# A change to a kernel

A Trainium2 kernel in raw Bass. Each change is traced through the code before it is run; then its result is given, and at the end why.

## The inputs

From the reference program:

~~~python
kernel_name = 'mk_xattn_seq_d1_seqx_r2_51e4e8'
~~~

The reference program's inputs, by name, type and shape:

~~~text
x: float32 [4, 2048, 640]
ctx_768: float32 [4, 154, 384]
L0_xattn_Wq: float32 [640, 640]
L0_xattn_Wk: float32 [384, 640]
L0_xattn_Wv: float32 [384, 640]
L0_xattn_Wq_ca: float32 [4, 640]
L0_xattn_Wk_ca: float32 [384, 640]
L0_xattn_Wv_ca: float32 [384, 640]
L0_xattn_Wout: float32 [640, 640]
L0_xattn_b_out: float32 [640]
~~~

## The kernel

This version passes the check below. Parts that the changes do not touch are left out, as marked.

~~~python
from contextlib import ExitStack
import numpy as np
import concourse.bass as bass
from concourse import mybir
F32 = mybir.dt.float32
F32R = mybir.dt.float32r
ACT = mybir.ActivationFunctionType
ALU = mybir.AluOpType
AX_X = mybir.AxisListType.X
B, S, HID = 4, 2048, 640
HEADS, DH = 8, 80
CAD, TOK, CTX = 384, 4, 154
KEYS = CTX - TOK
SCALE = float(DH) ** -0.5
P = 128
KT = HID // P
CT = CAD // P
CHUNK = 512
CHUNKS = S // CHUNK
ST = CHUNK // P
NST = S // P
VW = DH + 1
REM = KEYS - P
GRP = 4
KR = 120
# ... lines 26 to 29 left out
V_SHARED = [n for n in range(VT_HALF) if len(V_HEADS[n]) == 2]
ENC_W = max(KR * n % KEYS for n in range(VT_HALF)) + KR
HT = HEADS * TOK
# ... lines 33 to 36 left out
WIN = max(int(ROW_OF[CHUNK * i + CHUNK - 1]) - WIN0[i] + 1 for i in range(CHUNKS))
TILE_HEADS = [[h for h in range(HEADS) if h * DH < (j + 1) * P and (h + 1) * DH > j * P] for j in range(KT)]
PAIRS = [(j, h) for j in range(KT) for h in TILE_HEADS[j]]
PAIR_AT = {jh: n for n, jh in enumerate(PAIRS)}
BANK_HEADS = [[0, 1, 2], [3, 4, 5], [6, 7]]
def score_runs():
    runs = []
    for bank, heads in enumerate(BANK_HEADS):
        for j in range(KT):
            own = [h for h in TILE_HEADS[j] if h in heads]
            if own:
                runs.append((bank, j, own[0], len(own)))
    return runs
RUNS = score_runs()
SLOTS = S // P
def turns():
    order = []
    for s in range(SLOTS):
        c, t = divmod(s, ST)
# ... lines 56 to 64 stand in the diff
        order += [("o", s, 0), ("o", s, 1)]
    used, copied, use, bank = [0, 0], [0, 0], {}, 1
    for name in order:
        bank = name[2] if name[0] == "o" else 1 - bank
        use[name] = (bank, used[bank], copied[bank])
        used[bank] += 1
        copied[bank] += name[0] != "o"
# ... lines 72 to 81 left out
GX = CHUNKS * KT
# ... lines 83 to 85 left out
XT_STORES = [sum(m % XT_RING == n for m in range(KT, GX)) for n in range(XT_RING)]
XT_NTH = [sum(k % XT_RING == m % XT_RING for k in range(KT, m + 1)) for m in range(GX)]
Q0_MM = 3 * KT
RUNG = 16
DIFF = TOK - 1
YW = HEADS * DIFF
GYW = YW + TOK
SW = GYW + 1
PHASES, GROUPS = 2, 4
UNITS = CHUNKS * CT * GROUPS
# ... lines 96 to 114 stand in the diff
        order.append(("x", m))
        if m > KT and m % KT == 2:
            order.append(("g", m // KT - 1))
    return order + [("g", CHUNKS - 1)]
PIECES = turned_pieces()
E_W = GROUPS * CAD
def constants():
    ident = np.eye(P, dtype=np.float32)
    head_of = np.zeros((P, KT, HEADS), np.float32)
# ... lines 124 to 130 left out
    rem_of = np.zeros((KR, len(V_SHARED), 2), np.float32)
# ... lines 132 to 139 left out
class Steps:
    def __init__(self, eng, sem, rounds, per_round):
        self.eng, self.sem, self.base, self.per_round, self.n = eng, sem, rounds * per_round, per_round, 0
    def done(self, instruction):
        instruction.then_inc(self.sem, 1)
        self.n += 1
        self.eng.wait_ge(self.sem, self.base + self.n)
    def close(self):
        assert self.n == self.per_round, (self.n, self.per_round)
def cross_attention(nc, x, ctx, Wq, Wk, Wv, Wq_ca, Wk_ca, Wv_ca, Wout, b_out,
                    c_ident, c_head_of, c_block_of, c_pick, c_rem_of, c_last_row, c_hi_lo, c_spread, out):
    with ExitStack() as stack:
        def sb(name, shape, dt=F32):
            return stack.enter_context(nc.sbuf_tensor(name, shape, dt))
        def sem(name):
            return stack.enter_context(nc.semaphore(name))
# ... lines 156 to 160 left out
        wo_h, wo_l = sb("wo_h", [P, KT, HID], F32R), sb("wo_l", [P, KT, HID], F32R)
        vw2_b = sb("vw2_b", [3 * HT + 2, HID], F32R)
        vw2_all = nc.dram_tensor("vw2_all", (3, B * HT, HID), F32, kind="Internal").ap()
        gyw_b = sb("gyw_b", [P, len(PAIRS), GYW])
        gyw_all = nc.dram_tensor("gyw_all", (B, P, len(PAIRS) * GYW), F32, kind="Internal").ap()
        xc = sb("xc", [P, 2 * ST, HID])
        xt_h, xt_l = sb("xt_h", [P, KT, CHUNK], F32R), sb("xt_l", [P, KT, CHUNK], F32R)
        xt_raw = xt_l[:, :, :].bitcast(F32)
        xt_all = nc.dram_tensor("xt_all", (B * CHUNKS, P, KT * CHUNK), F32, kind="Internal").ap()
        y_all = sb("y_all", [P, NST, HEADS, SW + 3])
        y_flat = y_all[:, :, :, :].rearrange("p s h n -> p (s h n)")
        wk = y_flat[:, 0:CT * HID].rearrange("p (k n) -> p k n", k=CT)
        wv = y_flat[:, CT * HID:2 * CT * HID].rearrange("p (k n) -> p k n", k=CT)
        ca_rows4 = sb("ca_rows4", [TOK, CAD])
        ctx_in = sb("ctx_in", [P, 2, CAD])
        ca_hl = sb("ca_hl", [P, 2, CT, TOK])
# ... lines 177 to 183 stand in the diff
        z_norm = sb("z_norm", [WIN, CHUNKS * GROUPS, YW])
        s2_diff = sb("s2_diff", [WIN, 2, CHUNKS, YW])
        s2 = sb("s2", [WIN, CHUNKS, HT])
        s2_max = sb("s2_max", [WIN, CHUNKS * HEADS])
        p2 = sb("p2", [WIN, CHUNKS, HT])
        p2_rep = sb("p2_rep", [WIN, CHUNKS, 3, HT])
        p2_chunk = sb("p2_chunk", [WIN, 3 * HT])
        pick = sb("pick", [WIN, CHUNK])
        p2_rows = sb("p2_rows", [3 * HT + 2, 2, CHUNK], F32R)
        keys_h, keys_l = sb("keys_h", [P, len(PAIRS), KEYS], F32R), sb("keys_l", [P, len(PAIRS), KEYS], F32R)
        v_all = sb("v_all", [KR, 2, VT_HALF, 2, VW])
        qt_h, qt_l = sb("qt_h", [P, KT, CHUNK], F32R), sb("qt_l", [P, KT, CHUNK], F32R)
        neg_max = sb("neg_max", [P, 2, HEADS])
        o_rec = sb("o_rec", [P, HEADS])
        ot = sb("ot", [P, 2, 2, HID], F32R)
# ... lines 199 to 209 left out
        probs = work[:, at:at + HEADS * KEYS]
# ... lines 211 to 231 left out
        ps_t = stack.enter_context(nc.psum_tensor("ps_t", [P, 2, 512], F32))
        ps_s = stack.enter_context(nc.psum_tensor("ps_s", [P, 3, 512], F32))
        ps_w = stack.enter_context(nc.psum_tensor("ps_w", [P, 3, 512], F32))
# ... lines 235 to 257 left out
        max_full, max_free, cst_max, ca_full, ca_ready = (
            sem("max_full"), sem("max_free"), sem("cst_max"), sem("ca_full"), sem("ca_ready"))
# ... lines 260 to 263 left out
        s2_ready, e2_ready, p2_ready = sem("s2_ready"), sem("e2_ready"), sem("p2_ready")
        pick_in, p2c_ready = sem("pick_in"), sem("p2c_ready")
        vw2_out, vw2_in, t_high = sem("vw2_out"), sem("vw2_in"), sem("t_high")
        t_full, t_free = [sem("t_full0"), sem("t_full1")], [sem("t_free0"), sem("t_free1")]
        s_full, nmax_ready, p_ready = sem("s_full"), sem("nmax_ready"), sem("p_ready")
        ov_full, on_ready, ot_high, ot_low, y_full, ya_ready, y_ready = (
            sem("ov_full"), sem("on_ready"), sem("ot_high"), sem("ot_low"), sem("y_full"),
# ... lines 271 to 277 left out
        def bank_of(use):
            return T_USE[use][0]
        def filled(b, use):
            return b * T_USED[T_USE[use][0]] + T_USE[use][1] + 1
# ... lines 282 to 285 left out
        piece_bank = {piece: ps_t[:, n % 2, :] for n, piece in enumerate(PIECES)}
# ... lines 287 to 289 left out
        z_banks = [ps_s[0:WIN, 0, :], ps_w[0:WIN, 0, :]]
        def gy(bank):
            return ps_w[:, bank, 0:2 * HEADS * GYW].rearrange("p (t h n) -> p t h n", t=2, h=HEADS)
        def v_psum(n):
            wide = 2 * len(V_HEADS[n]) * DH
            bank = {1: ps_w[:, 0, :], 2: ps_w[:, 1, :], 3: ps_s[:, 2, :]}.get(n, ps_t[:, 1, :])
# ... lines 296 to 305 stand in the diff
            sp.dma_start(stage_w, Wq.rearrange("(k p) n -> p k n", p=P)).then_inc(su_wq_in, 16)
            sp.dma_start(wk, Wk_ca.rearrange("(k p) n -> p k n", p=P)).then_inc(su_in, 16)
            sp.dma_start(wv, Wv_ca.rearrange("(k p) n -> p k n", p=P)).then_inc(su_in, 16)
            sp.wait_ge(kv2_ready, 1)
            sp.dma_start(stage_w, Wout.rearrange("(k p) n -> p k n", p=P)).then_inc(su_wout_in, 16)
            sp.wait_ge(gyw_out, 16)
            for b in range(B):
# ... lines 313 to 318 left out
                sp.dma_start(ctx_in[0:REM, 1, :],
                             ctx[bass.ds(b, 1), P:KEYS, :].rearrange("a p n -> p (a n)")).then_inc(kv_in, 16)
                sp.dma_start(ca_rows4[:, :],
                             ctx[bass.ds(b, 1), KEYS:CTX, :].rearrange("a p n -> p (a n)")).then_inc(kv_in, 16)
# ... lines 323 to 325 left out
                sp.wait_ge(y_ready, START + b * NST)
# ... lines 327 to 329 left out
                for i in range(CHUNKS):
                    if i:
                        for kt in range(KT):
                            m = i * KT + kt
                            sp.wait_ge(xt_copied, b * GX + m + 1)
                            sp.dma_start(xt_all[bass.ds(b * CHUNKS + i, 1), :, kt * CHUNK:(kt + 1) * CHUNK].rearrange(
                                "a p n -> p (a n)"), xt[:, m % XT_RING, :]).then_inc(xt_stored[m % XT_RING], 16)
                    sp.wait_ge(gx_turned, b * GX + (i + 1) * KT)
# ... lines 338 to 341 left out
                def load_pick(c):
                    use = ("gather", c - 1)
                    sp.wait_ge(t_full[bank_of(use)], filled(b, use))
# ... lines 345 to 349 left out
                for c in range(1, CHUNKS):
# ... lines 351 to 356 left out
                    else:
                        use = ("q", c - 1, KT - 1)
                        sp.wait_ge(t_full[bank_of(use)], filled(b, use))
                    load_xt(c)
                    if c > 1:
                        sp.wait_ge(y_ready, START + b * SLOTS + (c - 1) * ST)
# ... lines 363 to 366 left out
        def _(pe):
# ... lines 368 to 417 left out
            for b in range(B):
                pe.wait_ge(kv_in, 16 * KV_LOADS * (b + 1))
                pe.wait_ge(y_ready, START + b * NST)
# ... lines 421 to 437 left out
                for n in V_ORDER:
                    if n == 1:
                        pe.wait_ge(ca_base_ready, PHASES * (b + 1))
# ... lines 441 to 445 left out
                def products(i, kt):
                    pe.wait_ge(xt_copied, b * GX + i * KT + kt + 1)
# ... lines 448 to 457 left out
                def piece_free(piece):
                    n = PIECES.index(piece)
                    if n >= 2:
                        kind, old = PIECES[n - 2]
                        if kind == "x":
                            pe.wait_ge(xt_copied, b * GX + old + 1)
                        else:
                            pe.wait_ge(g_ready, b * CHUNKS + old + 1)
                def turn_g(i):
                    pe.wait_ge(g_split, b * CHUNKS + i + 1)
                    piece_free(("g", i))
                    for t in range(ST):
                        last = turned(piece_bank[("g", i)][:, t * P:(t + 1) * P], gst[:, t, :, :].rearrange("p h k -> p (h k)"))
                    last.then_inc(gt_full, 1)
                def max_unit(u):
                    phase, q, ct, r, bank = unit(u)
                    if u >= M_BANKS:
                        pe.wait_ge(max_free, b * PHASES * UNITS + u - M_BANKS + 1)
                    else:
# ... lines 477 to 483 stand in the diff
                       True).then_inc(max_full, 1)
                def max_units(first, n):
                    for u in range(first, first + n):
                        max_unit(u)
                def queries0(n, count):
                    for n in range(n, min(n + count, KT * Q0_MM)):
                        j, r = divmod(n, Q0_MM)
                        kt, part = divmod(r, 3)
                        if r == 0 and j == 3:
                            pe.wait_ge(y_copied, 2 * CHUNKS * (b + 1))
                        elif r == 0 and j:
                            pe.wait_ge(q0_free, b * KT + min(j, 3))
                        if j == 0 and part == 0:
                            pe.wait_ge(xt_ready, b * CHUNKS * KT + kt + 1)
                        cols = slice(j * P, (j + 1) * P)
                        last = mm(q0_banks[j], (wq_h, wq_h, wq_l)[part][:, kt, cols], (xt_h, xt_l, xt_h)[part][:, kt, :],
# ... lines 500 to 506 stand in the diff
                        if kt == 0:
                            pe.wait_ge(xc_in[i % 2], 16 * (b * XC_LOADS + i // 2 + 1))
                        if m == 1:
# ... lines 510 to 532 stand in the diff
                        last = turned(ps_s[:, T_BANK, c * P:(c + 1) * P], cst[:, c, a, :])
                    last.then_inc(ca_full, 1)
                def scores(a, st):
                    if st == 0:
                        pe.wait_ge(ca_ready, b * PHASES + a + 1)
                        if a == 0:
                            pe.wait_ge(q0_free, b * KT + 4)
                            pe.wait_ge(g_ready, CHUNKS * (b + 1))
                    for p in range(2):
                        k = (a * NST + st) * 2 + p
                        if k >= 2:
                            pe.wait_ge(w_ready, b * PHASES * NST * 2 + k - 1)
                        for r in (2 * p, 2 * p + 1):
                            rows = slice(32 * r, 32 * r + 32)
                            last = mm(score_banks[p][:, r % 2, :], g[rows, st * P:(st + 1) * P], ca_mat[rows, a, :], True, True)
                        last.then_inc(sc_full, 1)
                def weigh(a, st):
                    n = a * NST + st
                    pe.wait_ge(w_ready, b * PHASES * NST * 2 + n * 2 + 2)
# ... lines 552 to 554 left out
                    if st == 0 and a:
                        pe.wait_ge(ssum_ready, b * PHASES + a)
# ... lines 557 to 560 left out
                def turn_z(a):
                    pe.wait_ge(ssum_ready, b * PHASES + a + 1)
                    if a == 0:
                        pe.wait_ge(p_ready, b * SLOTS + 1)
                    if a:
                        pe.wait_ge(w_ready, (b + 1) * PHASES * NST * 2)
# ... lines 567 to 569 left out
                tile0, chunk0 = b * SLOTS, b * CHUNKS
                def queries(c):
                    pe.wait_ge(ot_low, tile0 + c * ST - 1)
                    for j in range(KT):
                        use = ("q", c, j)
                        if j == 0:
                            pe.wait_ge(t_free[bank_of(use)], before(b, use))
                            pe.wait_ge(t_free[1 - bank_of(use)], before(b, ("q", c, 1)))
                        elif j > 1:
                            pe.wait_ge(t_free[bank_of(use)], before(b, use))
# ... lines 580 to 585 left out
                        last.then_inc(t_full[bank_of(use)], 1)
                def gather(c):
                    use = ("gather", c)
                    pe.wait_ge(pick_in, 16 * (chunk0 + c + 1))
                    pe.wait_ge(p2c_ready, chunk0 + c + 1)
                    pe.wait_ge(t_free[bank_of(use)], before(b, use))
                    mm(ps_t[0:3 * HT, bank_of(use), :], p2_chunk[:, :], pick[:, :], True, True).then_inc(t_full[bank_of(use)], 1)
                def tile_scores(s, banks=(0, 1, 2)):
                    c, t = divmod(s, ST)
                    if s and banks[0] == 0:
                        pe.wait_ge(p_ready, tile0 + s)
                    if s == 1 and banks[0] == 0:
                        pe.wait_ge(z_done, PHASES * b + 1)
                    seen = None
                    for bank, j, h0, hs in RUNS:
                        if bank not in banks:
                            continue
                        if s == 0 and bank < 2:
                            pe.wait_ge(max_free, b * PHASES * UNITS + PHASES * UNITS - 2 + bank)
                        elif s == 0:
                            pe.wait_ge(ca_ready, (b + 1) * PHASES)
                        elif t == 0:
                            pe.wait_ge(t_free[bank_of(("q", c, j))], copied(b, ("q", c, j)))
                        c0 = (h0 - BANK_HEADS[bank][0]) * KEYS
                        at = PAIR_AT[(j, h0)]
                        rows = slice(t * P, (t + 1) * P)
                        last = mm3(ps_s[:, bank, c0:c0 + hs * KEYS], qt_h[:, j, rows], qt_l[:, j, rows],
                                   keys_h[:, at:at + hs, :].rearrange("p h k -> p (h k)"),
                                   keys_l[:, at:at + hs, :].rearrange("p h k -> p (h k)"), bank != seen, True)
                        seen = bank
                    if banks[-1] == 2:
                        last.then_inc(s_full, 1)
                def turn_weights(s, parts):
                    if parts[0] == 0:
                        if s:
                            pe.wait_ge(ot_low, tile0 + s)
                        pe.wait_ge(p_ready, tile0 + s + 1)
                    for part in parts:
                        use = ("p", s, part)
                        bank = bank_of(use)
                        pe.wait_ge(t_free[bank], before(b, use))
# ... lines 627 to 629 left out
                        last.then_inc(t_full[bank], 1)
                def values(s):
                    banks = (2, 0)
                    for n in range(VT):
                        r, m = divmod(n, VT_HALF)
                        if n % GRP == 0:
                            use = ("p", s, n // GRP)
                            pe.wait_ge(t_free[bank_of(use)], copied(b, use))
                        if n == VT_HALF:
                            pe.wait_ge(ya_ready, START + tile0 + s)
                            if s == 0:
                                pe.wait_ge(z_done, PHASES * (b + 1))
# ... lines 642 to 646 left out
                def turn_o(s):
                    pe.wait_ge(on_ready, tile0 + s + 1)
                    for bank in range(2):
                        pe.wait_ge(t_free[bank], before(b, ("o", s, bank)))
                    for j in range(KT):
                        last = turned(ps_t_flat[:, j * P:(j + 1) * P], o_norm[:, j * P:(j + 1) * P])
                        if j in (3, 4):
                            last.then_inc(t_full[j - 3], 1)
                def project(s, half, kts=range(KT)):
                    c, t = divmod(s, ST)
                    if kts[0]:
                        pass
                    elif half == 0:
                        pe.wait_ge(ot_low, tile0 + s + 1)
                        if t == 0:
                            pe.wait_ge(t_free[bank_of(("gather", c))], copied(b, ("gather", c)))
                    else:
                        pe.wait_ge(y_ready, START + tile0 + s)
                    cols = slice(half * HALF, (half + 1) * HALF)
                    for kt in kts:
                        rows = slice(kt * P, (kt + 1) * P)
                        mm3(ps_w[:, half, 0:HALF], ot_h[:, s % 2, rows], ot_l[:, s % 2, rows], wo_h[:, kt, cols],
                            wo_l[:, kt, cols], kt == 0, False)
# ... lines 670 to 694 stand in the diff
                tile_scores(1, (1, 2))
                pe.wait_ge(vw2_in, 16 * 3 * (b + 1))
                for s in range(SLOTS):
                    c, t = divmod(s, ST)
                    if s and s + 1 < SLOTS:
# ... lines 700 to 711 stand in the diff
                    if s:
                        project(s - 1, 1, range(0, 2))
                    turn_o(s)
                    if s:
                        project(s - 1, 1, range(2, KT))
                project(SLOTS - 1, 0)
                project(SLOTS - 1, 1)
        @block.scalar
        def _(act):
            copy, exp = ACT.Copy, ACT.Exp
# ... lines 722 to 729 left out
            for b in range(B):
                act.dma_start(o_tile[b * TOK:(b + 1) * TOK, 1, 0:CAD], ctx[b, KEYS:CTX, :]).then_inc(su_in, 16)
# ... lines 732 to 736 left out
            for b in range(B):
                act.wait_ge(enc_full, b + 1)
                enc_psum = ps_t[:, 0, 0:CT * KEYS].rearrange("p (c k) -> p c k", c=CT)
                nc.scalar.activation(enc_t[:, :, 0:KEYS], enc_psum, copy).then_inc(enc_ready, 1)
                nc.scalar.activation(enc_t[:, :, KEYS:ENC_W], enc_psum[:, :, 0:ENC_W - KEYS], copy).then_inc(enc_ready, 1)
                for a in range(PHASES):
                    act.wait_ge(ca_base_full, b * PHASES + a + 1)
                    nc.scalar.activation(ca_mat[:, a, :], ps_w[:, a, 0:CAD], copy).then_inc(ca_base_ready, 1)
                for m, n in enumerate(V_ORDER):
                    act.wait_ge(v_full, VT_HALF * b + max(m + 1, 2))
                    for i in range(len(V_HEADS[n])):
                        last = nc.scalar.activation(v_all[:, :, n, i, 0:DH], v_psum(n)[:, :, i * DH:(i + 1) * DH], copy,
                                                    scale=rem_of[:, V_SHARED.index(n), i:i + 1] if n in V_SHARED else 1.0)
                    last.then_inc(vals_ready, 1)
                def copy_x(m):
                    i, kt = divmod(m, KT)
                    act.wait_ge(gx_turned, b * GX + m + 1)
                    slot = m % XT_RING
                    if m >= XT_RING:
                        old = m - XT_RING
                        act.wait_ge(gx_used, b * GX + old + 1)
# ... lines 758 to 762 left out
                def copy_y(i):
                    act.wait_ge(gx_used, b * GX + (i + 1) * KT)
                    for bank in range(2):
                        st = i * ST + 2 * bank
                        nc.scalar.activation(y_all[:, st:st + 2, :, 0:GYW], gy(bank), copy).then_inc(y_copied, 1)
# ... lines 768 to 773 left out
                for k in range(2):
                    act.wait_ge(stored[k], START + 16 * b * (SLOTS // 2))
                if b == 0:
                    act.wait_ge(vw2_out, 16 * 3)
                for m in range(GX):
                    i, kt = divmod(m, KT)
                    copy_x(m)
                    if 1 <= m <= KT:
                        act.wait_ge(xt_copied, b * GX + m)
# ... lines 783 to 797 left out
                tile0 = b * SLOTS
                def high(dst, use):
                    act.wait_ge(t_full[bank_of(use)], filled(b, use))
                    nc.scalar.activation(dst, ps_t[:, bank_of(use), :], copy).then_inc(t_high, 1)
                def x_high(c, kt):
                    act.wait_ge(xt_in, 16 * (b * (CHUNKS - 1) + c))
                    nc.scalar.activation(xt_h[:, kt, :], xt_raw[:, kt, :], copy).then_inc(xt_high, 1)
                def turned_weights(dst, src, use):
                    act.wait_ge(t_full[bank_of(use)], filled(b, use))
                    nc.scalar.activation(dst, src, copy).then_inc(t_free[bank_of(use)], 1)
                def remaining_weights(s):
# ... lines 809 to 825 stand in the diff
                    act.dma_start(out_rows[bass.ds(tile0 + s, 1)].rearrange("a p n -> p (a n)"),
                                  o_tile[:, s % 2, :]).then_inc(stored[s % 2], 16)
                for a in range(PHASES):
                    for st in range(NST):
                        n = a * NST + st
                        if a and st == 1:
                            act.wait_ge(w_used, (b * PHASES + a) * NST)
                            nc.scalar.activation(ssum[:, :], sums, copy).then_inc(ssum_ready, 1)
                        for p in range(2):
                            act.wait_ge(sc_full, (b * PHASES * NST + n) * 2 + p + 1)
                            if n >= E_BUFS:
# ... lines 837 to 844 stand in the diff
                nc.scalar.activation(p2[:, :, :], s2[:, :, :], exp, scale=SCALE).then_inc(e2_ready, 1)
                for s in range(SLOTS):
                    c, t = divmod(s, ST)
                    if t == ST - 1 and c + 1 < CHUNKS:
                        for j in range(KT):
                            high(qt_h[:, j, :], ("q", c + 1, j))
                    use = ("p", s, 0)
                    turned_weights(probs_t[0:KR, 0:GRP, :], ps_t[0:KR, bank_of(use), :].rearrange("p (r s) -> p r s", r=GRP), use)
                    if s + 1 < SLOTS:
                        weights(s + 1)
                    else:
                        remaining_weights(s)
# ... lines 857 to 861 left out
                    for bank in range(2):
                        act.wait_ge(t_full[bank], filled(b, ("o", s, bank)))
# ... lines 864 to 866 left out
            for k in range(2):
                act.wait_ge(stored[k], START + 16 * B * SLOTS // 2)
        @block.gpsimd
        def _(pool):
# ... lines 871 to 875 left out
        def _(dve):
# ... lines 877 to 891 left out
            v.tensor_copy(small_t, ps_s[:, 2, 0:n]).then_inc(su_turned_ready, 1)
# ... lines 893 to 940 left out
            for b in range(B):
# ... lines 942 to 957 left out
                for m in range(len(PAIRS) + 1):
                    if m < len(PAIRS):
                        j, h = PAIRS[m]
                        v.tensor_scalar(keys_h[:, m, :], k_psum(j), head_of[:, j, h:h + 1], None, ALU.mult).then_inc(keys_high, 1)
                    if m:
                        j, h = PAIRS[m - 1]
                        dve.wait_ge(keys_high, b * len(PAIRS) + m)
                        last = v.scalar_tensor_tensor(keys_l[:, m - 1, :], k_psum(j), head_of[:, j, h:h + 1],
                                                      keys_h[:, m - 1, :], ALU.mult, ALU.subtract)
                last.then_inc(keys_ready, 1)
                splits = Steps(dve, dve_split, b, CHUNKS)
                def split_g(i):
# ... lines 970 to 972 left out
                    st = i * ST
                    raw = y_all[:, st:st + ST, :, YW:GYW]
                    v.tensor_copy(gst[:, :, :, TOK:2 * TOK].bitcast(F32R), raw)
                    splits.done(v.tensor_copy(gst[:, :, :, 0:TOK].bitcast(F32R), raw))
                    v.tensor_tensor(gst[:, :, :, 2 * TOK:3 * TOK].bitcast(F32R), raw, gst[:, :, :, 0:TOK],
# ... lines 978 to 995 stand in the diff
                    dve.wait_ge(q0_high, b * KT + j + 1)
                    v.tensor_tensor(qt_l[:, j, :], q0_banks[j], qt_h[:, j, :], ALU.subtract).then_inc(q0_free, 1)
                per_chunk = CT * GROUPS
                for kt in range(KT):
# ... lines 1000 to 1020 stand in the diff
                def maximum(s):
                    dve.wait_ge(s_full, tile0 + s + 1)
                    v.tensor_reduce(neg_max[:, s % 2, 0:6].rearrange("p (a h) -> p a h", a=2),
                                    ps_s[:, 0:2, 0:3 * KEYS].rearrange("p a (h k) -> p a h k", h=3), AX_X, ALU.max)
                    steps.done(v.tensor_reduce(neg_max[:, s % 2, 6:8], ps_s[:, 2, 0:2 * KEYS].rearrange("p (h k) -> p h k", h=2),
                                               AX_X, ALU.max))
                    v.tensor_scalar(neg_max[:, s % 2, :], neg_max[:, s % 2, :], -SCALE, None, ALU.mult).then_inc(nmax_ready, 1)
                maximum(0)
                zs = Steps(dve, dve_z, b, 4)
                def head_means(a):
                    dve.wait_ge(z_full, b * PHASES + a + 1)
                    z = z_banks[a].rearrange("p (n k) -> p n k", k=32)
                    zs.done(v.reciprocal(z_rec[:, :], z[:, :, GYW]))
                    v.tensor_tensor(z_norm[:, :, :], z[:, :, 0:YW],
                                    z_rec[:, :].unsqueeze(2).broadcast_to([WIN, CHUNKS * GROUPS, YW]), ALU.mult).then_inc(z_done, 1)
                    dve.wait_ge(z_done, b * PHASES + a + 1)
# ... lines 1037 to 1039 left out
                def low(dst, high_part, use):
                    dve.wait_ge(t_high, b * T_HIGHS + T_HIGH[use] + 1)
                    v.tensor_tensor(dst, ps_t[:, bank_of(use), :], high_part, ALU.subtract).then_inc(t_free[bank_of(use)], 1)
# ... lines 1043 to 1047 left out
                shares = Steps(dve, dve_p2, b, 6)
                by_head = lambda a: a[:, :, :].rearrange("p w (h t) -> p (w h) t", t=TOK)
                spread_t = s2_max[:, :].unsqueeze(2).broadcast_to([WIN, CHUNKS * HEADS, TOK])
# ... lines 1051 to 1055 left out
                v.tensor_tensor(by_head(s2)[:, :, 1:TOK], diffs, spread_t[:, :, 0:DIFF], ALU.subtract).then_inc(s2_ready, 1)
                def pick_window(c):
                    v.tensor_copy(p2_chunk[:, :], p2_rep[:, c, :, :].rearrange("p r n -> p (r n)")).then_inc(p2c_ready, 1)
                def picked(c):
                    use = ("gather", c)
                    dve.wait_ge(t_full[bank_of(use)], filled(b, use))
                    steps.done(v.tensor_copy(p2_rows[0:3 * HT, c % 2, :], ps_t[0:3 * HT, bank_of(use), :]))
                    low_rows = slice(2 * HT, 3 * HT)
                    v.tensor_tensor(p2_rows[low_rows, c % 2, :], ps_t[low_rows, bank_of(use), :], p2_rows[low_rows, c % 2, :],
                                    ALU.subtract).then_inc(t_free[bank_of(use)], 1)
                def turned_weights(s):
                    use = ("p", s, 1)
                    dve.wait_ge(t_full[bank_of(use)], filled(b, use))
                    v.tensor_copy(probs_t[0:KR, GRP:2 * GRP, :],
                                  ps_t[0:KR, bank_of(use), :].rearrange("p (r s) -> p r s", r=GRP)).then_inc(t_free[bank_of(use)], 1)
                def normalise(s):
                    for r in range(2):
                        dve.wait_ge(ov_full, (tile0 + s) * 2 + r + 1)
                        o = ps_w[:, 2 if r == 0 else 0, 0:GRP * VW].rearrange("p (q v) -> p q v", q=GRP)
                        steps.done(v.reciprocal(o_rec[:, r * GRP:(r + 1) * GRP], o[:, :, DH]))
                        last = v.tensor_tensor(o_norm[:, r * HALF:(r + 1) * HALF].rearrange("p (q d) -> p q d", q=GRP),
                                               o[:, :, 0:DH],
                                               o_rec[:, r * GRP:(r + 1) * GRP].unsqueeze(2).broadcast_to([P, GRP, DH]), ALU.mult)
                    last.then_inc(on_ready, 1)
                def add_rows(s, half):
                    c, t = divmod(s, ST)
                    if half == 0:
                        dve.wait_ge(stored[s % 2], START + 16 * (b * (SLOTS // 2) + s // 2))
                        if t == 0:
                            dve.wait_ge(xc_in[c % 2], 16 * (b * XC_LOADS + XC_AT[c]))
                    dve.wait_ge(y_full, (tile0 + s) * 2 + half + 1)
# ... lines 1087 to 1117 stand in the diff
                    if c + 1 < CHUNKS:
                        for kt in X_AT[t]:
                            x_low(c + 1, kt)
                    dve.wait_ge(ot_high, tile0 + s + 1)
                    v.tensor_tensor(ot_l[:, s % 2, :], ps_t_flat[:, 0:HID], ot_h[:, s % 2, :], ALU.subtract).then_inc(ot_low, 1)
                    if s:
                        add_rows(s - 1, 1)
                add_rows(SLOTS - 1, 0)
                add_rows(SLOTS - 1, 1)
                steps.close()
# ... lines 1128 to 1130 left out
def kernel(**inputs):
# ... lines 1132 to 1136 left out
    for name, a in [(n, inputs[n]) for n in _INS] + [(n, consts[n]) for n in _CONSTS]:
        a = np.ascontiguousarray(a)
        arrays[f"in_{name}_dram"] = a
        args.append(nc.dram_tensor(f"in_{name}_dram", a.shape, mybir.dt.from_np(a.dtype), kind="ExternalInput").ap())
# ... lines 1141 to 1144 left out
~~~

## The check

Each version is built for the chip and then run in the instruction-level simulator with its race detector on. The run must end, and the outputs must be finite and agree with the reference within bounds. A version can fail by a data race, a semaphore race, a deadlock, NaN or inf, wrong values, a read of memory that it has not written, or a refusal by the build. The simulator fills memory that was never written with NaN and refuses most reads of bytes that still belong to an earlier tile. The race detector takes semaphore waits and drains, with what follows from them, as order. Queue order serves between TensorE's matmuls and transposes, except in the row-tile case below; on another engine it does not order a compute instruction's write after an earlier compute instruction's read, whatever the distance. It also counts as data races, when nothing orders them, two engines on one PSUM bank and 32-partition quadrant, reads included; two matmuls from different row tiles of one tiling mode into one bank and quadrant; and two Pool instructions in which different Q7 cores both read or both write the same 16 partitions, the cores being counted from each operand's start partition. A wait on an engine's compute instruction covers its earlier compute instructions. Most reads of SBUF or PSUM bytes last written under another tensor's name are refused, padding included.

## Change 1, to the kernel above

~~~diff
--- before.py
+++ after.py
@@ -56,9 +56,9 @@
         ahead = c + 1 < CHUNKS
         if t == ST - 1 and ahead:
             order += [("q", c + 1, j) for j in range(KT)]
+        if s == 1:
+            order.append(("gather", 0))
         order += [("p", s, part) for part in range(3)]
-        if s == 0:
-            order.append(("gather", 0))
         if ahead:
             if t == GATHER_AT:
                 order.append(("gather", c + 1))
@@ -96,19 +96,23 @@
 M_BANKS = 3
 T_BANK = 2
 E_BUFS = 2
-def unit_steps():
-    ahead, after, u = [(0, 0)] * (GX + 1), [(0, 0)] * (GX + 1), 0
-    for q in range(CHUNKS - 1):
-        for step, (n, table) in enumerate(((2, after), (3, after), (2, after), (3, ahead), (2, after))):
-            m = KT * q + KT + 3 + step
-            if m <= GX:
-                table[m] = (u, n)
-                u += n
-    return ahead, after, u
-UNITS_AHEAD, UNITS_AFTER, TAIL = unit_steps()
-UNITS_BEFORE_SPLIT, UNITS_BEFORE_LOW = 7, 10
-Q0_FILL = [0] * 8 + [4, 4, 4, 3, 0, 4, 4, 4, 3, 0, 4, 4, 4]
-Q0_TAIL, Q0_CHAIN = 2, 3
+UNITS_EARLY = 6
+def unit_order():
+    early, late = [], []
+    for q in range(CHUNKS):
+        units = [(ct, r) for ct in range(CT) for r in range(GROUPS)]
+        early += [(0, q, ct, r) for ct, r in units]
+        n = UNITS_EARLY if q + 2 < CHUNKS else 0
+        early += [(1, q, ct, r) for ct, r in units[:n]]
+        late += [(1, q, ct, r) for ct, r in units[n:]]
+    return early + late, len(early)
+UNIT_ORDER, PHASE0_UNITS = unit_order()
+UNIT_STEPS = {8: 4, 9: 4, 10: 4, 11: 3, 12: 3, 13: 4, 14: 4, 15: 4, 16: 3, 17: 3, 18: 4, 19: 4, 20: 4}
+UNITS_AHEAD_AT = (11, 16, 20)
+UNITS_BEFORE_SPLIT, UNITS_BEFORE_LOW = 12, 15
+Q0_FILL = [0] * 8 + [4, 4, 4, 3, 0, 4, 4, 4, 3, 0, 2, 2, 2]
+Q0_SPLIT, Q0_TURNED, Q0_PAIR, Q0_CHAIN = 9, 3, 3, 3
+UNITS_STEP = 3
 def turned_pieces():
     order = []
     for m in range(GX):
@@ -177,7 +181,7 @@
         cst = sb("cst", [P, CT, PHASES, P])
         ca_mat = sb("ca_mat", [P, PHASES, CAD], F32R)
         gst = sb("gst", [P, ST, HEADS, RUNG])
-        unit_max = sb("unit_max", [P, CT * GROUPS, CHUNKS])
+        unit_max = sb("unit_max", [P, PHASES, CT * GROUPS, CHUNKS])
         row_max = sb("row_max", [P, CT, GROUPS])
         ssum = sb("ssum", [P, CAD])
         z_rec = sb("z_rec", [WIN, CHUNKS * GROUPS])
@@ -296,10 +300,7 @@
             at = 2 * DH if n == VT_HALF - 1 else 0
             return bank[0:KR, at:at + wide].rearrange("p (r n) -> p r n", r=2)
         def unit(u):
-            phase, v = divmod(u, UNITS)
-            q, v = divmod(v, CT * GROUPS)
-            ct, r = divmod(v, GROUPS)
-            return phase, q, ct, r, ps_s[:, u % M_BANKS, :]
+            return (*UNIT_ORDER[u], ps_s[:, u % M_BANKS, :])
         @block.sync
         def _(sp):
             sp.dma_start(ident[:, :], c_ident).then_inc(su_wq_in, 16)
@@ -477,7 +478,7 @@
                         pe.wait_ge(keys_ready, b + 1)
                     if phase == 0 and ct == 0 and r == 0:
                         pe.wait_ge(g_ready, b * CHUNKS + q + 1)
-                    if phase and u % M_BANKS == T_BANK and u < UNITS + M_BANKS:
+                    if u % M_BANKS == T_BANK and PHASE0_UNITS <= u < PHASE0_UNITS + M_BANKS:
                         pe.wait_ge(ca_ready, b * PHASES + 1)
                     rows = slice(32 * r, 32 * r + RUNG * phase + 3 * TOK)
                     mm(bank, ca_mat[rows, phase, ct * P:(ct + 1) * P], g[rows, q * CHUNK:(q + 1) * CHUNK], True,
@@ -500,7 +501,7 @@
                                   r == 0, r == Q0_MM - 1)
                         if r == Q0_MM - 1:
                             last.then_inc(q0_full, 1)
-                done = 0
+                done, first = 0, 0
                 for m in range(GX + 1):
                     if m < GX:
                         i, kt = divmod(m, KT)
@@ -510,23 +511,28 @@
                             pe.wait_ge(vals_ready, VT_HALF * b + 2)
                         piece_free(("x", m))
                         turn_x(i % 2, kt, piece_bank[("x", m)], gx_turned)
-                    max_units(*UNITS_AHEAD[m])
+                    units = UNIT_STEPS.get(m, 0)
+                    if m in UNITS_AHEAD_AT:
+                        max_units(first, units)
                     if m >= 1:
                         i, kt = divmod(m - 1, KT)
                         products(i, kt)
                         if i and kt == 1:
                             turn_g(i - 1)
-                    max_units(*UNITS_AFTER[m])
+                    if m not in UNITS_AHEAD_AT:
+                        max_units(first, units)
+                    first += units
                     queries0(done, Q0_FILL[m])
                     done += Q0_FILL[m]
-                for u in range(TAIL, UNITS):
-                    n = Q0_MM * 3 - done if u == TAIL else Q0_TAIL if KT * Q0_MM - done > 3 * Q0_CHAIN else 0
-                    queries0(done, n)
-                    done += n
-                    max_unit(u)
-                    if u == TAIL + 2:
-                        turn_g(CHUNKS - 1)
-                queries0(done, Q0_CHAIN)
+                queries0(done, Q0_SPLIT)
+                turn_g(CHUNKS - 1)
+                done += Q0_SPLIT
+                queries0(done, Q0_TURNED)
+                done += Q0_TURNED
+                for u in range(first, PHASE0_UNITS, 2):
+                    max_units(u, 2)
+                    queries0(done, Q0_PAIR)
+                    done += Q0_PAIR
                 def turn_ca(a):
                     pe.wait_ge(cst_max, b * PHASES + a + 1)
                     for c in range(CT):
@@ -670,25 +676,31 @@
                     if kts[-1] == KT - 1:
                         mm(ps_w[:, half, 0:HALF], p2_rows[:, c % 2, t * P:(t + 1) * P], vw2_b[:, cols], False,
                            True).then_inc(y_full, 1)
+                queries0(done, Q0_CHAIN)
                 turn_ca(0)
                 queries0(done + Q0_CHAIN, KT * Q0_MM)
-                max_units(UNITS, 2)
+                max_units(PHASE0_UNITS, 2)
                 scores(0, 0)
+                first = PHASE0_UNITS + 2
                 for st in range(NST):
                     if st + 1 < NST:
                         scores(0, st + 1)
-                    max_units(UNITS + 2 + 3 * st, 3 if st + 1 < NST else 1)
+                    units = min(UNITS_STEP, PHASES * UNITS - first)
+                    max_units(first, units)
+                    first += units
                     weigh(0, st)
-                tile_scores(0, (0,))
-                turn_ca(1)
-                tile_scores(0, (1,))
+                    if st == 12:
+                        tile_scores(0, (0,))
+                    if st == 13:
+                        turn_ca(1)
+                        tile_scores(0, (1,))
                 scores(1, 0)
                 tile_scores(0, (2,))
                 for st in range(NST):
                     if st + 1 < NST:
                         scores(1, st + 1)
                     weigh(1, st)
-                    if st == 7:
+                    if st == 10:
                         turn_z(0)
                 tile_scores(1, (0,))
                 turn_z(1)
@@ -700,12 +712,13 @@
                         if t == ST - 1:
                             queries(c + 1)
                         tile_scores(s + 1)
+                    if s == 1:
+                        pe.wait_ge(ot_low, tile0 + 1)
+                        gather(0)
                     turn_weights(s, (0, 1))
                     if s:
                         project(s - 1, 0)
                     turn_weights(s, (2,))
-                    if s == 0:
-                        gather(0)
                     if c + 1 < CHUNKS and t == GATHER_AT:
                         gather(c + 1)
                     values(s)
@@ -809,17 +822,20 @@
                     use = ("p", s, 2)
                     turned_weights(probs_t[0:KR, 2 * GRP:VT, :],
                                    ps_t[0:KR, bank_of(use), 0:(VT - 2 * GRP) * P].rearrange("p (r s) -> p r s", s=P), use)
+                def weight(s, h):
+                    bank, c = h // 3, h % 3
+                    return nc.scalar.activation(probs[:, h * KEYS:(h + 1) * KEYS], ps_s[:, bank, c * KEYS:(c + 1) * KEYS], exp,
+                                                bias=neg_max[:, s % 2, h:h + 1], scale=SCALE)
                 def weights(s):
-                    if s:
-                        use = ("p", s - 1, 1)
-                        act.wait_ge(t_full[bank_of(use)], filled(b, use))
+                    use = ("p", s - 1, 1)
+                    act.wait_ge(t_full[bank_of(use)], filled(b, use))
+                    if s == 1:
+                        remaining_weights(s - 1)
                     act.wait_ge(nmax_ready, tile0 + s + 1)
                     for h in range(HEADS):
-                        if s and (h + 1) * KEYS > 2 * GRP * KR >= h * KEYS:
+                        if s > 1 and (h + 1) * KEYS > 2 * GRP * KR >= h * KEYS:
                             remaining_weights(s - 1)
-                        bank, c = h // 3, h % 3
-                        last = nc.scalar.activation(probs[:, h * KEYS:(h + 1) * KEYS], ps_s[:, bank, c * KEYS:(c + 1) * KEYS], exp,
-                                                    bias=neg_max[:, s % 2, h:h + 1], scale=SCALE)
+                        last = weight(s, h)
                     last.then_inc(p_ready, 1)
                 def store(s):
                     act.wait_ge(y_ready, START + tile0 + s + 1)
@@ -837,8 +853,12 @@
                                 act.wait_ge(w_used, b * PHASES * NST + n - E_BUFS + 1)
                             nc.scalar.activation(e_buf[n % E_BUFS][:, 2 * p:2 * p + 2, :], score_banks[p], exp,
                                                  scale=SCALE).then_inc(w_ready, 1)
-                        if a and st == 3:
-                            weights(0)
+                        if a and 1 <= st <= HEADS:
+                            if st == 1:
+                                act.wait_ge(nmax_ready, tile0 + 1)
+                            last = weight(0, st - 1)
+                            if st == HEADS:
+                                last.then_inc(p_ready, 1)
                 act.wait_ge(w_used, (b + 1) * PHASES * NST)
                 nc.scalar.activation(ssum[:, :], sums, copy).then_inc(ssum_ready, 1)
                 act.wait_ge(s2_ready, START + b + 1)
@@ -978,18 +998,19 @@
                                     ALU.subtract).then_inc(g_split, 1)
                 def unit_maxima(first, n):
                     for u in range(first, first + n):
-                        _, q, ct, r, bank = unit(u)
+                        a, q, ct, r, bank = unit(u)
                         dve.wait_ge(max_full, b * PHASES * UNITS + u + 1)
                         n = ct * GROUPS + r
-                        v.tensor_reduce(unit_max[:, n, q:q + 1], bank, AX_X, ALU.max).then_inc(max_free, 1)
+                        v.tensor_reduce(unit_max[:, a, n, q:q + 1], bank, AX_X, ALU.max).then_inc(max_free, 1)
                 maxima = Steps(dve, dve_max, b, 2 * PHASES)
                 def place_maxima(a):
-                    dve.wait_ge(max_free, b * PHASES * UNITS + (a + 1) * UNITS)
-                    maxima.done(v.tensor_reduce(row_max[:, :, :].rearrange("p c r -> p (c r)"), unit_max[:, :, :], AX_X, ALU.max))
+                    dve.wait_ge(max_free, b * PHASES * UNITS + (PHASE0_UNITS, PHASES * UNITS)[a])
+                    maxima.done(v.tensor_reduce(row_max[:, :, :].rearrange("p c r -> p (c r)"), unit_max[:, a, :, :], AX_X, ALU.max))
                     at = RUNG * a + 3 * TOK
                     high, low = by_rung[:, :, a, :, at], by_rung[:, :, a, :, at + 1]
                     maxima.done(v.tensor_scalar(high.bitcast(F32R), row_max[:, :, :], -1.0, None, ALU.mult))
                     v.scalar_tensor_tensor(low.bitcast(F32R), row_max[:, :, :], -1.0, high, ALU.mult, ALU.subtract).then_inc(cst_max, 1)
+                def take_ca(a):
                     dve.wait_ge(ca_full, b * PHASES + a + 1)
                     v.tensor_copy(ca_mat[:, a, :], ps_s[:, T_BANK, 0:CAD]).then_inc(ca_ready, 1)
                 def q0_lows(j):
@@ -1000,21 +1021,26 @@
                     dve.wait_ge(xt_high, b * CHUNKS * KT + kt + 1)
                     v.tensor_tensor(xt_l[:, kt, :], xt[:, kt, :], xt_h[:, kt, :], ALU.subtract).then_inc(xt_ready, 1)
                 split_g(0)
+                first = 0
                 for i in range(1, CHUNKS):
-                    first = (i - 1) * per_chunk
+                    chunk = per_chunk + (UNITS_EARLY if i < CHUNKS - 1 else 0)
                     unit_maxima(first, UNITS_BEFORE_SPLIT)
                     split_g(i)
-                    unit_maxima(first + UNITS_BEFORE_SPLIT, UNITS_BEFORE_LOW - UNITS_BEFORE_SPLIT)
-                    q0_lows(i - 1)
-                    unit_maxima(first + UNITS_BEFORE_LOW, per_chunk - UNITS_BEFORE_LOW)
+                    if i < CHUNKS - 1:
+                        unit_maxima(first + UNITS_BEFORE_SPLIT, UNITS_BEFORE_LOW - UNITS_BEFORE_SPLIT)
+                        q0_lows(i - 1)
+                        unit_maxima(first + UNITS_BEFORE_LOW, chunk - UNITS_BEFORE_LOW)
+                    first += chunk
                 splits.close()
-                unit_maxima(UNITS - per_chunk, UNITS_BEFORE_SPLIT)
+                q0_lows(2)
+                unit_maxima(first, per_chunk)
+                place_maxima(0)
                 q0_lows(3)
-                unit_maxima(UNITS - per_chunk + UNITS_BEFORE_SPLIT, per_chunk - UNITS_BEFORE_SPLIT)
-                place_maxima(0)
+                take_ca(0)
                 q0_lows(4)
-                unit_maxima(UNITS, UNITS)
+                unit_maxima(PHASE0_UNITS, PHASES * UNITS - PHASE0_UNITS)
                 place_maxima(1)
+                take_ca(1)
                 maxima.close()
                 tile0 = b * SLOTS
                 steps = Steps(dve, dve_tile, b, CHUNKS + 3 * SLOTS)
@@ -1087,31 +1113,31 @@
                     cols = slice(half * HALF, (half + 1) * HALF)
                     v.tensor_tensor(o_tile[:, s % 2, cols], ps_w[:, half, 0:HALF], xc[:, c % 2 * ST + t, cols],
                                     ALU.add).then_inc((ya_ready, y_ready)[half], 1)
-                maximum(1)
-                dve.wait_ge(e2_ready, b + 1)
-                shares.done(v.tensor_reduce(s2_max[:, :], by_head(p2), AX_X, ALU.add))
-                shares.done(v.reciprocal(s2_max[:, :], s2_max[:, :]))
-                shares.done(v.tensor_tensor(by_head(p2), by_head(p2), spread_t, ALU.mult))
-                for r in range(3):
-                    last = v.tensor_copy(p2_rep[:, :, r, :], p2[:, :, :])
-                last.then_inc(p2_ready, 1)
-                shares.close()
-                dve.wait_ge(p2_ready, b + 1)
-                pick_window(0)
                 for s in range(SLOTS):
                     c, t = divmod(s, ST)
                     if t == ST - 1 and c + 1 < CHUNKS:
                         for j in range(KT):
                             low(qt_l[:, j, :], qt_h[:, j, :], ("q", c + 1, j))
-                    if s and s + 1 < SLOTS:
+                    if s + 1 < SLOTS:
                         maximum(s + 1)
+                    if s == 1:
+                        picked(0)
                     if c + 1 < CHUNKS and t == GATHER_AT:
                         pick_window(c + 1)
                     turned_weights(s)
+                    if s == 0:
+                        dve.wait_ge(e2_ready, b + 1)
+                        shares.done(v.tensor_reduce(s2_max[:, :], by_head(p2), AX_X, ALU.add))
+                        shares.done(v.reciprocal(s2_max[:, :], s2_max[:, :]))
+                        shares.done(v.tensor_tensor(by_head(p2), by_head(p2), spread_t, ALU.mult))
+                        for r in range(3):
+                            last = v.tensor_copy(p2_rep[:, :, r, :], p2[:, :, :])
+                        last.then_inc(p2_ready, 1)
+                        shares.close()
+                        dve.wait_ge(p2_ready, b + 1)
+                        pick_window(0)
                     if s:
                         add_rows(s - 1, 0)
-                    if s == 0:
-                        picked(0)
                     if c + 1 < CHUNKS and t == GATHER_AT:
                         picked(c + 1)
                     normalise(s)
~~~

### Trace

1. Hunks in order.
- `turns()`: gather 0 moves from after the weights of s=0 to before those of s=1 (`ps_t` banks, `t_full`/`t_free`).
- Unit tables: `UNIT_ORDER`, `PHASE0_UNITS`, `UNIT_STEPS`, `Q0_*`.
- `unit_max` gains a phase axis (192 bytes more per partition).
- `unit(u)` reads the table; bank stays `u % 3` of `ps_s`.
- PE: `ca_ready` condition, step loop, tail, phase 0 and phase 1 loops, gather 0 at s=1.
- ACT: `weight`, `weights`, and the heads of tile 0 spread over st=1..8.
- DVE: maxima, `place_maxima`/`take_ca` split, `q0_lows` order, `maximum(1)`, the share block, `picked(0)`.

2. Unit table. Chunks 0 and 1 give 12+6 units each, chunks 2 and 3 give 12 each: `PHASE0_UNITS` = 60. Late units are 6+6+12+12 = 36, total 96 = PHASES*UNITS. `UNIT_STEPS` gives 18 (m=8..12), 18 (13..17), 12 (18..20) = 48. The tail `range(48, 60, 2)` makes 6 pairs. The count matches.

3. q0 count. `Q0_FILL` has 21 entries, sum 15+15+6 = 36. Then 9 gives 45, 3 gives 48, six times 3 gives 66, `Q0_CHAIN` gives 69, and the last call runs to KT*Q0_MM = 75. Each product group is issued once, in order.

4. Does an early phase 1 unit read something not ready? It reads `ca_mat[rows, 1, ...]` and g of chunk q. PE has passed `pe.wait_ge(ca_base_ready, PHASES * (b + 1))`, which counts both phases. Unit 12 (phase 1, q=0) follows unit 0, which waited `g_ready` for q=0. Unit 30 likewise follows unit 18. Both operands are written.

5. DVE against PE, first chunk. DVE takes units 0..11, `split_g(1)`, 12..14, `q0_lows(0)`, 15..17. PE issues 0..11 by m=10, 12..14 ahead at m=11, q0 group 0 complete at m=11 (4+4+4+3), and `turn_g(1)` at m=12, before units 15..17. `turn_g(1)` needs `g_split` 2, given after 12 maxima. Unit 18 at m=13 follows `turn_g(1)`. No cycle.

6. Middle and last chunk. Units 18..29 end at m=15, 30..32 come at m=16, q0 group 1 ends at m=16, `turn_g(2)` is at m=17. Units 36..47 end at m=20, then DVE `split_g(3)`. PE finishes group 2 at 45 and calls `turn_g(3)`, whose split precedes DVE's `q0_lows(2)`. Group 3 waits `y_copied`. Group 4 starts at product 60 and waits `q0_free` 3, met by `q0_lows(2)`, ahead of units 48..59. `q0_lows(3)` needs product 59, issued in the tail pairs. ACT's exact placement of the high halves is left out. The old code also finished group 2 before `turn_g(3)`, and it needed the g copy of chunk 3 (unit 36) at product 55, before group 3 ended; the new order keeps both relations.

7. Can `turn_ca(0)` overwrite bank 2 too soon? `place_maxima(0)` waits `max_free` 60 and its `cst_max` gates the PE; unit 59 is the last in bank 2. Units 60 and 61 use banks 0 and 1. Unit 62 is caught by `PHASE0_UNITS <= u < PHASE0_UNITS + M_BANKS` and waits `ca_ready`. DVE gives `take_ca(0)` before units 60 onward, needing `q0_lows(3)` first, whose inputs PE has issued. Closed.

8. Write after read on DVE, which queue order does not cover. `row_max` is read by the last instruction of `place_maxima(0)`, no longer followed at once by the `ca_full` wait. The next write of it is in `place_maxima(1)`, and `take_ca(0)` between them waits `ca_full`, which follows `cst_max`. `unit_max` reads are waited by `maxima.done`. The steps per batch remain 2 * PHASES.

9. Phase 0 loop. From first=62, three per st: 95 after st=10, one at st=11, none later. At st=12 `tile_scores(0, (0,))` waits 94: the last bank 0 unit is 93. At st=13 bank 1 waits 95: last unit 94. `turn_ca(1)` waits `cst_max`, set after `max_free` 96, so bank 2 (unit 95) is free. `take_ca(1)` lets `scores(1, 0)` and the bank 2 scores pass.

10. Is `nmax_ready` reachable at ACT a=1, st=1? PE issues `tile_scores(0, (2,))` after `scores(1, 0)`, whose `w_ready` waits come from phase 0. DVE runs `maximum(0)` after `take_ca(1)`. So yes. Eight heads take st=1..8, and the eighth increments `p_ready`. `turn_z(0)` writes `ps_s` bank 0 after waiting `p_ready`, and at st=10 that requires only ACT's st=8. The final `ssum` copy waits `w_used` of the last weigh, after `turn_z(0)`. The aliasing of `probs` inside `work` is left out; `nmax_ready` implies PE and DVE have finished units and `turn_ca(1)`.

11. Bank turns. s=0: parts 0,1,0, then o. s=1: gather bank 0, parts 1,0,1. "o" does not count in `t_free`, so gather could overwrite bank 0 of o; `pe.wait_ge(ot_low, tile0 + 1)` closes that. Gather's `before` is `START` + 2 for batch 0 (both s=0 parts in bank 0); s=1 part 1 waits until `picked(0)` has freed the bank. The order list and the PE order agree, and DVE calls `picked(0)` before `turned_weights(1)`.

12. Gather chain. DVE at s=0: `maximum(1)`, `turned_weights(0)`, share block, `pick_window(0)`, normalise. `e2_ready` comes from ACT before its tile loop. PE at s=1 then has `p2c_ready`. `project(0, 0)` comes after gather 0 and waits its copy. Steps stay 16+32+4. `pick_window(1)` follows `picked(0)` if GATHER_AT is at least 1, so `p2_chunk` is not overwritten during the read.

13. Could SP be held back? `load_pick(1)` waits gather 0, now at s=1. If `load_xt(1)` came behind it while `x_low(1, kt)` runs at s=0, there would be a cycle: `ot_low` 1 follows `x_low`. The position of the `load_pick` calls and `X_AT` are left out, so the printed lines do not show it.

14. ACT `weights(1)`: it waits part 1, runs `remaining_weights(0)`, then all heads. `probs` is overwritten only after PE has read all parts. Part 2 on PE needs only part 0's copy. No cycle.

15. Weighing: counts, banks and buffers close. The riskiest new access is gather 0 into `ps_t` bank 0 after o, closed by the `ot_low` wait; the residual doubt is SP's unseen load order. The forecast is a pass.

Verdict before the run: it passes the check (chance of passing: 77 in 100).

### Result

The version passed the check. It also gave the right result on a Trainium2 chip.

## Why change 1 passed

A near version failed with a data race:

~~~text
PsumBankConflict: PSUM bank conflict (core 0): PE WRITE(ps_t) and the earlier Activation READ(ps_t) both use PSUM bank 0, partitions 0-31, and nothing orders them: the earlier instruction is Activation instruction #156 and engine PE is only synchronized with Activation instructions through #153.
Prior Instruction I-11794 : ACT Activation wait:S[t_full1]>=2 out=[dt.float32r@ot_set:[[2560, 128], [1, 640]]] in=[dt.float32@ps_t_set:[[1024, 128], [1, 640]], 0, 1, 0] func=ActivationFunctionType.Copy  update:S[ot_high]++1
[cut]
~~~

From that version to this one:

~~~diff
--- before.py
+++ after.py
@@ -714,4 +714,5 @@
                         tile_scores(s + 1)
                     if s == 1:
+                        pe.wait_ge(ot_low, tile0 + 1)
                         gather(0)
                     turn_weights(s, (0, 1))
~~~

The easiest place to break is `gather(0)`, now the first PE write to `ps_t` at s=1. By `turns()`, s=0 uses banks 0, 1, 0 for its parts, then both banks for o, so the gather takes bank 0. Its `before(b, use)` counts `copied`, and `copied[bank] += name[0] != "o"` leaves o out. For batch 0 the `t_free` wait is therefore `START` + 2, the 2 met by parts 0 and 2 of s=0. It says nothing of the o reads.

The added `pe.wait_ge(ot_low, tile0 + 1)` covers them. DVE increments `ot_low` on its own read of `ps_t_flat`, after `dve.wait_ge(ot_high, tile0 + s + 1)`, so ACT's read is ordered too.

The near version lacks only this line. Its message names an Activation read of 640 columns of `ps_t`, waiting `t_full1` >= 2 and updating `ot_high`: the o copy of s=0. The PE writer is not named; likely it is the gather matmul. The `ot_low` wait inside `turn_weights` came after it.

In the starting kernel the gather ran at s=0, before `turn_o(0)`. The wait counts come from the code. That one bank and quadrant shared by two engines needs ordering is the PSUM page's rule in the Trainium skill, and the message's.

The trace in hindsight. Step 11 decided it: "o" is not counted in `t_free`, the gather lands in bank 0 with a wait of `START` + 2, and the `ot_low` wait closes the gap. Recounted, these agree: 60 + 36 units, 48 in the step loop, 75 products, last units 93 and 94 for banks 0 and 1, 52 tile steps.



Step 13 rested on the left-out `load_pick` calls and `X_AT`; the pass shows that no such cycle exists. Step 6 left ACT's high halves open and step 10 the place of `probs` in `work`; the pass shows no fault there in the simulator. Step 12's condition on `GATHER_AT` fits the message: a gather of chunk 1 at s=0 would make that wait 3, not 2.

To carry over. When a PSUM write is moved past another use of its bank, check that the semaphore count it waits on includes that use's readers; here o is released through `ot_low`, not `t_free`, so the moved gather needs its own wait.
